# A change to a kernel

A Trainium2 kernel in raw Bass for eight cores. Each change is traced through the code before it is run; then its result is given, and at the end why.

## The inputs

From the reference program:

~~~python
kernel_name = 'mk_sandwich_d1_jaxref_2048_765626'
def setup_inputs(seed: int = 0):
    np.random.seed(seed)
    _w = jnp.asarray
    def _L0_attn_setup():
        import jax, jax.numpy as jnp
        import numpy as np
        D_MODEL = 2048
        N_HEADS = 16
        HEAD_DIM = D_MODEL // N_HEADS
        B, T = (2, 2048)
        key = jax.random.key(seed)
        ks = jax.random.split(key, 9)
        s = 0.02
        x = jax.random.normal(ks[0], (B, T, D_MODEL), dtype=jnp.float32)
        Wq = jax.random.normal(ks[1], (N_HEADS, D_MODEL, HEAD_DIM), dtype=jnp.float32) * s
        bq = jax.random.normal(ks[2], (N_HEADS, HEAD_DIM), dtype=jnp.float32) * s
        Wk = jax.random.normal(ks[3], (N_HEADS, D_MODEL, HEAD_DIM), dtype=jnp.float32) * s
        bk = jax.random.normal(ks[4], (N_HEADS, HEAD_DIM), dtype=jnp.float32) * s
        Wv = jax.random.normal(ks[5], (N_HEADS, D_MODEL, HEAD_DIM), dtype=jnp.float32) * s
        bv = jax.random.normal(ks[6], (N_HEADS, HEAD_DIM), dtype=jnp.float32) * s
        Wo = jax.random.normal(ks[7], (D_MODEL, D_MODEL), dtype=jnp.float32) * s
        bo = jax.random.normal(ks[8], (D_MODEL,), dtype=jnp.float32) * s
        return {'x': x, 'Wq': Wq, 'bq': bq, 'Wk': Wk, 'bk': bk, 'Wv': Wv, 'bv': bv, 'Wo': Wo, 'bo': bo}
    _L0_attn_in = _L0_attn_setup()
    def _L0_ffn_setup():
        import jax, jax.numpy as jnp
        import numpy as np
        EPS = 1e-07
        def per_token_quant_int8(x, eps=EPS):
            absmax = jnp.max(jnp.abs(x), axis=-1, keepdims=True)
            scale = jnp.maximum(absmax, eps) / 127.0
            q = jnp.clip(jnp.round(x / scale), -128, 127).astype(jnp.int8)
            return (q, scale)
        key = jax.random.key(seed)
        k1, k2, k3, k4 = jax.random.split(key, 4)
        B, S, IN, OUT = (4, 4096, 2048, 2048)
        x = jax.random.normal(k1, (B, S, IN), dtype=jnp.float32)
        weight = jax.random.randint(k2, (OUT, IN), -127, 128, dtype=jnp.int32).astype(jnp.int8)
        w_scale = jax.random.uniform(k3, (OUT, 1), dtype=jnp.float32) * 0.01 + 0.0001
        bias = jax.random.normal(k4, (OUT,), dtype=jnp.float32)
        return {'x': x, 'weight': weight, 'w_scale': w_scale, 'bias': bias}
    _L0_ffn_in = _L0_ffn_setup()
    _d = {
        "L0_attn_x": _L0_attn_in["x"],
        "L0_attn_Wq": _L0_attn_in["Wq"],
        "L0_attn_bq": _L0_attn_in["bq"],
        "L0_attn_Wk": _L0_attn_in["Wk"],
        "L0_attn_bk": _L0_attn_in["bk"],
        "L0_attn_Wv": _L0_attn_in["Wv"],
        "L0_attn_bv": _L0_attn_in["bv"],
        "L0_attn_Wo": _L0_attn_in["Wo"],
        "L0_attn_bo": _L0_attn_in["bo"],
        "L0_ffn_weight": _L0_ffn_in["weight"],
        "L0_ffn_w_scale": _L0_ffn_in["w_scale"],
        "L0_ffn_bias": _L0_ffn_in["bias"],
    }
    _x0 = _d["L0_attn_x"]
    _d["L0_attn_x"] = jax.random.normal(jax.random.fold_in(jax.random.key(seed), 1), (4, 4096, 2048), dtype=_x0.dtype)
    del _x0
    return _d
~~~

## The kernel

This version passes the check below. Parts that the changes do not touch are left out, as marked.

~~~python
import contextlib
import numpy as np
import ml_dtypes
import concourse.bass as bass
import concourse.mybir as mybir
from concourse.bass_utils import run_bass_kernel_spmd
F32 = mybir.dt.float32
BF16 = mybir.dt.bfloat16
I8 = mybir.dt.int8
ALU = mybir.AluOpType
AF = mybir.ActivationFunctionType
AX = mybir.AxisListType
LN_EPS = 1e-5
Q_EPS = 1e-7
ROUND = 12582912.0
T, C, H, D = 4096, 2048, 16, 128
NT = T // 128
KC = C // 128
NG = 4
SCALE = float(D) ** -0.5
LAG = 3
RP = 16
SB = 8
V2_AT = 10
class Plan:
    def __init__(self, tiles, chunks, queries, jobs, rounds):
        self.tiles, self.chunks, self.queries, self.jobs = tiles, chunks, queries, jobs
        self.rounds = rounds
        self.NK, self.NC = len(tiles), len(queries)
        self.q0 = queries[0][0]
        self.NQ = sum(n for _, n in queries)
        self.NJ = len(jobs)
        self.job_of = {job: j for j, job in enumerate(jobs)}
        self.last_k = max(j for j, (kind, _) in enumerate(jobs) if kind == "k")
        self.keys = []
# ... lines 36 to 38 left out
        self.steps = [(c, v) + k for c, ks in enumerate(self.keys) for v, k in enumerate(ks)]
        self.N = len(self.steps)
        self.first = [0]
        for ks in self.keys:
            self.first.append(self.first[-1] + len(ks))
        self.groups = [1 if len(ks) < 8 else 4 for ks in self.keys]
        self.masks = [0]
        for k in self.steps:
            self.masks.append(self.masks[-1] + k[4])
        self.ends = [v % SB == SB - 1 or v == len(self.keys[c]) - 1
                     for c, v, *_ in self.steps]
        self.batch = [sum(self.ends[:i]) for i in range(self.N)]
        self.NB = sum(self.ends)
        self.bounds = {}
        for j, (kind, c) in enumerate(jobs):
            if kind == "q":
                self.bounds[j] = ("q", c)
        for r, ks in enumerate(rounds):
            self.bounds[max(self.job_of[("k", c)] for c in ks)] = ("k", r)
        self.round_at = {c: (r, i) for r, ks in enumerate(rounds) for i, c in enumerate(ks)}
        self.done = [min(i for i in range(self.N) if self.filler(i + 1) >= 16 * j + 16)
                     for j in range(self.NJ)]
        self.comb_at = [self.first[c + 1] - 1 + LAG + 4 for c in range(self.NC)]
        taken = {x % self.N for x in self.comb_at}
        self.bound_at = {}
        for j in sorted(self.bounds):
            at = self.done[j] + 3
            while at % self.N in taken:
                at += 1
            taken.add(at % self.N)
            self.bound_at[at] = j
        order = []
        for t in range(self.NK):
# ... lines 72 to 90 left out
        self.misc = {use: n for n, use in enumerate(uses)}
        self.bound_order = [self.bounds[j][1] for j in sorted(self.bounds)
                            if self.bounds[j][0] == "q"]
    def filler(self, i):
        return min(16 * self.NJ, (16 * self.NJ * i + self.N - 3) // (self.N - 2))
    def bound_due(self, g):
        for h in (g // self.N + 1, g // self.N):
            i = g - (h - 1) * self.N
            if 1 <= h < H and i in self.bound_at:
                return h, self.bound_at[i]
        return None
    def comb_due(self, g):
        for h in (g // self.N, g // self.N - 1):
            i = g - h * self.N
            if 0 <= h < H and i in self.comb_at:
                return h, self.comb_at.index(i)
        return None
    def bounded_before(self, h, j):
        kind = self.jobs[j][0]
        before = [(g, i) for g in (h - 1, h) for i in self.bounds
                  if g >= 0 and self.bounds[i][0] == kind and (g, i) < (h, j)]
        return max(before) if before else None
    def xt(self, t, kc):
        a, n = next((a, n) for a, n in self.chunks if a <= t < a + n)
        return a * 128 * KC + kc * n * 128 + (t - a) * 128
    def frees(self, lo, hi):
        of = [j for j, (kind, c) in enumerate(self.jobs)
              for a, n in [(self.queries if kind == "q" else self.chunks)[c]]
              for x, m in self.chunks if x <= a < x + m
              if x * 128 * KC < hi and (x + m) * 128 * KC > lo]
        return max(of) if of else None
PLANS = [
    Plan(list(range(21)),
         [(0, 4), (4, 4), (8, 4), (12, 3), (15, 3), (18, 3)],
         [(0, 4), (4, 4), (8, 4), (12, 3), (15, 3), (18, 3)],
         [("q", 0), ("k", 5), ("k", 4), ("k", 3), ("q", 5), ("q", 4), ("q", 3),
          ("k", 0), ("k", 1), ("k", 2), ("q", 1), ("q", 2)],
         [[5, 4, 3], [0, 1, 2]]),
    Plan(list(range(20, 32)) + list(range(20)),
         [(4 * c, 4) for c in range(8)],
         [(1, 3), (4, 4), (8, 4)],
         [("q", 0), ("k", 7), ("k", 6), ("k", 5), ("k", 4), ("k", 3),
          ("k", 0), ("k", 1), ("k", 2), ("q", 1), ("q", 2)],
         [[7, 6, 5, 4], [3, 0, 1, 2]]),
]
NKM = max(p.NK for p in PLANS)
NQM = max(p.NQ for p in PLANS)
NCM = max(p.NC for p in PLANS)
KQ = max(p.NK + p.NQ for p in PLANS) * 128
SEMS = (["const_in", "cst", "wqk0", "wqk1"]
        + ["wv%d%d" % (s, k) for s in range(2) for k in range(4)] + ["bv%d" % g for g in range(NG)]
        + ["x_in%d" % i for i in range(3)]
        + ["bn_a", "ve_a", "sd_a", "rs_a", "nm_a", "ln_a", "tp_mm", "tp_ev"]
        + ["job_mm", "job_ev"] + ["vs%d" % i for i in range(4)] + ["vl0", "vl1"]
        + ["sq_ok", "misc_mm", "misc_rd", "kr_ok", "km_ok", "bt_ok", "pw_ok", "negb_ok"]
        + ["s_mm", "exp_ok", "mask_ok", "pv_mm", "den_mm", "hi_ok", "lo_ok", "rec_ok", "y_ev"]
        + ["ys%d" % i for i in range(4)]
        + ["wo%d" % i for i in range(4)] + ["w8%d" % i for i in range(4)]
        + ["cc_in", "bo_in", "bo_a", "bo_ok", "yj0", "yj1", "xc0", "xc1", "xc2"]
# ... lines 150 to 152 left out
class Seen:
    def __init__(self, eng, sems):
        self.eng, self.sems, self.top = eng, sems, {}
    def wait_ge(self, name, value):
        if value > self.top.get(name, 0):
            self.top[name] = value
            self.eng.wait_ge(self.sems[name], value)
def build_nc():
# ... lines 161 to 163 left out
    def dram(name, shape, dtype, kind=None):
        return (nc.dram_tensor(name, shape, dtype, kind=kind) if kind else
                nc.dram_tensor(name, shape, dtype)).ap()
# ... lines 167 to 177 left out
    masks_in = dram("masks_in", [128, 2 * 128], BF16, "ExternalInput")
# ... lines 179 to 182 left out
    with contextlib.ExitStack() as top:
        S = {k: top.enter_context(nc.semaphore(k)) for k in SEMS}
        base = 8448
        area = base + 2 * KC * T
        KB = 1024
        def at(name, shape, dtype, off):
            return nc.alloc_sbuf_tensor_at(name, shape, dtype, offset=off)
# ... lines 190 to 192 left out
        ident = at("ident", [128, 128], BF16, small)
# ... lines 194 to 220 left out
        A = area + 3 * KB
# ... lines 222 to 230 left out
        yT = at("yT", [128, 4, 512], BF16, A + 27 * KB)
# ... lines 232 to 234 left out
        lo = at("lo", [128, 512], BF16, A + 49 * KB)
        P = at("P", [128, RP, 512], BF16, A + 50 * KB)
        rb = at("rb", [128, 512], F32, A + 66 * KB)
        x1 = [at("x1_0", [128, C], F32, A), at("x1_1", [128, C], F32, A + 8 * KB),
              at("x1_2", [128, C], F32, A + 16 * KB)]
        wrk = at("wrk", [128, C], F32, A + 24 * KB)
        yj = at("yj", [128, 2, H, 128], BF16, A + 32 * KB)
# ... lines 242 to 244 left out
        qx = at("qx", [128, 2, KC, 128], BF16, A + 56 * KB)
        wsc = at("wsc", [128, C], F32, A + 68 * KB)
        fb = at("fb", [128, C], F32, A + 76 * KB)
        bof = at("bof", [128, C], F32, A)
        bhi = at("bhi", [128, C], BF16, A + 44 * KB)
        with nc.psum_tensor("tp", [128, 4, 1024], BF16) as tp:
            pass
        ps = top.enter_context(nc.psum_tensor("ps", [128, 8, 512], F32))
        S_BANK, Y_BANK, DEN, MISC, JOB = 0, 2, 4, 5, 6
        def xt_cols(pl, t0, n, kc):
            o = pl.xt(t0, kc)
            return xT[:, o:o + n * 128]
        def xt_half(pl, t, u):
            n = (pl.xt(t, 1) - pl.xt(t, 0)) // 128
            o = pl.xt(t, 8 * u)
            first = next(a for a, m in pl.chunks if a <= t < a + m)
            o -= (t - first) * 128
            return xT[:, o:o + 8 * n * 128].rearrange("p (k n) -> p k n", n=n * 128)[
                :, :, (t - first) * 128:(t - first) * 128 + 128]
        def k_cols(pl, h, a, n):
            return kq[h % 2][:, a * 128:(a + n) * 128]
        def q_cols(pl, h, a, n):
            o = (pl.NK + a - pl.q0) * 128
            return kq[h % 2][:, o:o + n * 128]
        def wo_cols(n, kc):
            o = (7 - n) * KC * 512 + kc * 512
            return xT[:, o:o + 512]
        def w8_cols(n, kc):
            o = (3 - n) * KC * 512 + kc * 512
            return xT[:, o:o + 512]
        def tile_order(pl):
            order = [("o", 0)]
            for j in range(1, pl.NQ):
                order += [("o", j), ("f", j - 1)]
            return order + [("f", pl.NQ - 1)]
        def sync_program(sp, pl):
            w = Seen(sp, S)
            NK, NQ, N = pl.NK, pl.NQ, pl.N
            def load_x(t):
                if t >= 3:
                    w.wait_ge("ln_a", t - 2)
                sp.dma_start(out=xin[:, t % 3, :], in_=x_seq[t * 128:(t + 1) * 128, :]
                             ).then_inc(S["x_in%d" % (t % 3)], 16)
            def store_v(g, t):
                n = pl.v_no[(g, t)]
                w.wait_ge("job_ev", pl.job_no[("v", g, t)] + 1)
                sp.dma_start(out=v_g[g, t * 128:(t + 1) * 128, :], in_=vst[:, n % 4, :]
                             ).then_inc(S["vs%d" % (n % 4)], 16)
            def load_bv(g):
                sp.dma_start(out=bvb[:, g * 512:(g + 1) * 512], in_=bv_b[:, g * 512:(g + 1) * 512]
                             ).then_inc(S["bv%d" % g], 16)
            load_x(0)
            sp.dma_start(out=ident[:, :], in_=masks_in[:, 0:128]).then_inc(S["const_in"], 16)
            load_x(1)
            load_bv(0)
            load_x(2)
            sp.dma_start(out=tri[:, :], in_=masks_in[:, 128:256]).then_inc(S["const_in"], 16)
            sp.dma_start(out=bqk[:, :], in_=bqk_cols).then_inc(S["const_in"], 16)
            load_x(3)
            for t in range(NK):
# ... lines 305 to 319 left out
            for h in range(H):
                if h >= 1 and h + 1 < H:
                    load_v(sp, w, pl, h + 1)
                if h == H - 1:
                    w.wait_ge("job_mm", pl.kq_end[H - 1])
                    sp.dma_start(out=wsc[:, :], in_=wsc_b).then_inc(S["cc_in"], 16)
                    sp.dma_start(out=fb[:, :], in_=fbias_b).then_inc(S["cc_in"], 16)
                    w.wait_ge("pv_mm", (H - 1) * N)
                    sp.dma_start(out=bof[0:1, :], in_=bo_row).then_inc(S["bo_in"], 16)
                    sp.dma_start(out=bof[32:33, :], in_=bo_row).then_inc(S["bo_in"], 16)
                for c, (a, m) in enumerate(pl.queries):
                    n = h * pl.NC + c
                    w.wait_ge("y_ev", n + 1)
                    sp.dma_start(
                        out=yt_h[a - pl.q0:a - pl.q0 + m, :, h, :].rearrange("t d q -> d t q"),
                        in_=yT[:, n % 4, 0:m * 128].rearrange("d (t q) -> d t q", q=128)
                        ).then_inc(S["ys%d" % (n % 4)], 16)
            def load_y(j):
                if j >= 2:
                    w.wait_ge("o_mm", 4 * (j - 1))
                for i in range(4):
                    w.wait_ge("ys%d" % i, 16 * len(range(i, H * pl.NC, 4)))
                sp.dma_start(out=yj[:, j % 2, :, :], in_=yt_h[j, :, :, :]
                             ).then_inc(S["yj%d" % (j % 2)], 16)
            def load_xc(j):
                if j >= 3:
                    w.wait_ge("out%d" % (j % 3), 16 * (j // 3))
                if j == 0:
                    w.wait_ge("bo_ok", 1)
                t = pl.q0 + j
                sp.dma_start(out=x1[j % 3][:, :], in_=x_seq[t * 128:(t + 1) * 128, :]
                             ).then_inc(S["xc%d" % (j % 3)], 16)
            load_y(0)
            load_y(1)
            w.wait_ge("y_ev", H * pl.NC)
            load_xc(0)
            load_xc(1)
# ... lines 357 to 370 left out
            for i in range(3):
                w.wait_ge("out%d" % i, 16 * len(range(i, NQ, 3)))
        def load_v(sp, w, pl, h):
            g, p = h // 4, h % 2
            last = max(pl.v_no[(g, t)] for t in range(pl.NK))
            for i in range(4):
                w.wait_ge("vs%d" % i, 16 * len(range(i, last + 1, 4)))
            if h < 2:
                w.wait_ge("job_mm", pl.v_end[2])
            else:
                w.wait_ge("pv_mm", (h - 1) * pl.N)
            sp.dma_start(out=v_sb[p][:, 0:pl.NK, :],
                         in_=v_g[g, 0:pl.NK * 128, (h % 4) * 128:(h % 4) * 128 + 128]
                         .rearrange("(t p) d -> p t d", p=128)).then_inc(S["vl%d" % p], 16)
        def store_out(sp, w, j):
            w.wait_ge("res_ok", j + 1)
            sp.dma_start(out=out_t[j * 128:(j + 1) * 128, :], in_=x1[j % 3][:, :]
                         ).then_inc(S["out%d" % (j % 3)], 16)
        def gpsimd_program(g, pl):
            w = Seen(g, S)
            NC, N = pl.NC, pl.N
            def load_wv(grp, k):
                s = grp % 2
                g.dma_start(out=wv[s][:, 4 * k:4 * k + 4, :],
                            in_=wv_p[grp, :, k * 2048:(k + 1) * 2048]
                            ).then_inc(S["wv%d%d" % (s, k)], 16)
            def load_wqk(h):
                p = 0 if h == 0 else (h - 1) % 2
                if h == 1:
                    w.wait_ge("job_mm", pl.kq_end[0])
                if h == 2:
                    w.wait_ge("job_ev", pl.v_end[3])
                    for i in range(4):
                        w.wait_ge("vs%d" % i, 16 * len(range(i, NG * pl.NK, 4)))
                if h >= 3:
                    w.wait_ge("job_mm", pl.kq_end[h - 2])
                g.dma_start(out=wqk[p][:, 0, :, :], in_=wq_p[h, :, :]).then_inc(S["wqk%d" % p], 16)
                g.dma_start(out=wqk[p][:, 1, :, :], in_=wk_p[h, :, :]).then_inc(S["wqk%d" % p], 16)
# ... lines 409 to 467 left out
        def tensor_program(pe, pl):
            w = Seen(pe, S)
            NK, NQ, NJ, NC, N = pl.NK, pl.NQ, pl.NJ, pl.NC, pl.N
            def transposes(t):
                w.wait_ge("ln_a", t + 1)
                for u in (2 * t, 2 * t + 1):
                    if u >= 4:
                        w.wait_ge("tp_ev", u - 3)
                    for k in range(8):
                        kc = (u % 2) * 8 + k
                        mm = pe.transpose(tp[:, u % 4, k * 128:(k + 1) * 128],
                                          xln[:, t % 2, kc * 128:(kc + 1) * 128], ident[:, :])
                    mm.then_inc(S["tp_mm"], 1)
            def open_job(job):
                if job >= 2:
                    w.wait_ge("job_ev", job - 1)
                return JOB + job % 2
            def v_job(grp, t):
                b = open_job(pl.job_no[("v", grp, t)])
                w.wait_ge("tp_ev", 2 * t + 2)
                for kc in range(KC):
                    w.wait_ge("wv%d%d" % (grp % 2, kc // 4), 16 * (grp // 2 + 1))
                    mm = pe.matmul(ps[:, b, :], xt_cols(pl, t, 1, kc), wv[grp % 2][:, kc, :],
                                   start=(kc == 0), stop=(kc == KC - 1))
                mm.then_inc(S["job_mm"], 1)
            def kq_matmul(h, m):
                j, kc = m // 16, m % 16
                kind, c = pl.jobs[j]
                a, n = (pl.queries if kind == "q" else pl.chunks)[c]
                p = 0 if h == 0 else (h - 1) % 2
                job = pl.job_no[("kq", h, j)]
                if kc == 0:
                    open_job(job)
                    w.wait_ge("wqk%d" % p, 32 * ((h + 1) // 2 + 1 if p == 0 else h // 2))
                mm = pe.matmul(ps[:, JOB + job % 2, 0:n * 128],
                               wqk[p][:, 0 if kind == "q" else 1, kc, :],
                               xt_cols(pl, a, n, kc), start=(kc == 0), stop=(kc == 15))
                if kc == 15:
                    mm.then_inc(S["job_mm"], 1)
            def open_misc(*use):
                if pl.misc[use] >= 1:
                    w.wait_ge("misc_rd", pl.misc[use])
            def bound_sums(h, j):
                kind, i = pl.bounds[j]
                w.wait_ge("sq_ok", h * NJ + j + 1)
                open_misc("bound", h, j)
                if kind == "q":
# ... lines 515 to 524 left out
            def scores(s):
                h, i = s // N, s % N
                c, v, kt, q0, _ = pl.steps[i]
                a, n = pl.queries[c]
                if v == 0:
                    j = max(pl.job_of[("q", c)], pl.last_k)
                    w.wait_ge("job_ev", pl.job_no[("kq", h, j)] + 1)
                if s >= 2:
                    w.wait_ge("exp_ok", s - 1)
                pe.matmul(ps[:, S_BANK + s % 2, q0 * 128:n * 128], k_cols(pl, h, kt, 1),
                          q_cols(pl, h, a + q0, n - q0), start=True, stop=True
                          ).then_inc(S["s_mm"], 1)
            def values(s):
                h, i = s // N, s % N
# ... lines 539 to 541 left out
                if masked:
                    w.wait_ge("mask_ok", h * pl.masks[N] + pl.masks[i + 1])
                else:
                    w.wait_ge("exp_ok", s + 1)
                if v == 0:
                    w.wait_ge("vl%d" % (h % 2), 16 * (h // 2 + 1))
                    if n >= 2:
                        w.wait_ge("y_ev", n - 1)
                pe.matmul(ps[:, Y_BANK + n % 2, q0 * 128:m], v_sb[h % 2][:, kt, :],
                          P[:, s % RP, q0 * 128:m], start=(v == 0),
                          stop=(v == len(pl.keys[c]) - 1)).then_inc(S["pv_mm"], 1)
            def sums(s):
                h, i = s // N, s % N
                c, v = pl.steps[i][:2]
                m = 128 * pl.queries[c][1]
                n, gr = h * NC + c, pl.groups[c]
                if v < SB and n >= 1:
                    w.wait_ge("lo_ok", n)
                for u in range(v - v % SB, v + 1):
                    q0, q = pl.keys[c][u][1], u % gr
                    mm = pe.matmul(ps[32 * q:32 * q + 32, DEN, q0 * 128:m], ones[:, 0:32],
                                   P[:, (s - v + u) % RP, q0 * 128:m],
                                   start=(u < gr), stop=(u >= len(pl.keys[c]) - gr))
                mm.then_inc(S["den_mm"], 1)
            def combine(h, c):
                sel = sel1 if pl.groups[c] == 1 else sel4
                m = 128 * pl.queries[c][1]
                w.wait_ge("lo_ok", h * NC + c + 1)
                open_misc("comb", h, c)
                pe.matmul(ps[:, MISC, 0:m], sel[:, :], hi[:, 0:m], start=True, stop=False)
                pe.matmul(ps[:, MISC, 0:m], sel[:, :], lo[:, 0:m], start=False, stop=True
                          ).then_inc(S["misc_mm"], 1)
            w.wait_ge("const_in", 48)
            transposes(0)
            for t in range(NK):
                if t + 1 < NK:
# ... lines 578 to 581 left out
            for t in range(V2_AT):
                v_job(1, t)
            w.wait_ge("cst", 1)
            for j in range(NJ):
                for kc in range(KC):
# ... lines 587 to 594 left out
            for s in range(H * N + LAG + 5):
                h, i = s // N, s % N
                if s < H * N:
                    scores(s)
                    if h + 1 < H:
                        for m in range(pl.filler(i), pl.filler(i + 1)):
                            kq_matmul(h + 1, m)
                if pl.comb_due(s):
                    combine(*pl.comb_due(s))
# ... lines 604 to 606 left out
                if 0 <= u < H * N:
                    values(u)
                    if pl.ends[u % N]:
                        sums(u)
            w.wait_ge("bo_ok", 1)
            for kind, j in tile_order(pl):
                if kind == "o":
# ... lines 614 to 619 left out
                    if j == 0:
                        w.wait_ge("y_ev", H * NC)
                    for n in range(4):
                        w.wait_ge("wo%d" % n, 64)
# ... lines 624 to 641 left out
        def scalar_program(a, pl):
            w = Seen(a, S)
            NK, NQ, NC, N = pl.NK, pl.NQ, pl.NC, pl.N
# ... lines 645 to 658 left out
                    a.activation(xt_half(pl, t, u % 2),
                                 tp[:, u % 4, :].rearrange("p (k n) -> p k n", n=128), AF.Copy
                                 ).then_inc(S["tp_ev"], 1)
            for s in range(H * N):
                h, i = s // N, s % N
                c, v, _, q0, _ = pl.steps[i]
                m = 128 * pl.queries[c][1]
                if v == 0:
                    w.wait_ge("negb_ok", h * NC + pl.bound_order.index(c) + 1)
                w.wait_ge("s_mm", s + 1)
                if s < RP:
                    for r in range(4):
                        w.wait_ge("vs%d" % r, 16 * len(range(r, NG * NK, 4)))
                else:
                    r = s - RP
                    w.wait_ge("pv_mm", r + 1)
                    w.wait_ge("den_mm", (r // N) * pl.NB + pl.batch[r % N] + 1)
                k = (h % 2) * NC + c
                a.activation(P[:, s % RP, q0 * 128:m], ps[:, S_BANK + s % 2, q0 * 128:m],
                             AF.Exp, bias=negb[:, k:k + 1], scale=SCALE).then_inc(S["exp_ok"], 1)
            def deviation(i):
                w.wait_ge("ve_c", i + 1)
                if i >= 1:
                    w.wait_ge("rs_c", i)
                a.activation(c_sd[:, :], c_ve[:, :], AF.Sqrt).then_inc(S["sd_c"], 1)
            def quantize(j):
                w.wait_ge("rc_ok", j + 1)
                a.activation(wrk[:, :], wrk[:, :], AF.Identity, bias=rnd[:, :],
                             scale=d_rc[:, j % 2:j % 2 + 1]).then_inc(S["qt_ok"], 1)
            def last_norm(j, i):
                deviation(i)
                w.wait_ge("nm_c", i + 1)
                w.wait_ge("fb_ok", j + 1)
                a.activation(fo[:, :], fo[:, :], AF.Identity, bias=c_nm[:, i % 4:i % 4 + 1],
                             scale=c_rs[:, i % 4:i % 4 + 1]).then_inc(S["ln4"], 1)
# ... lines 694 to 718 left out
        def vector_program(v, pl):
            w = Seen(v, S)
            NK, NQ, NJ, NC, N = pl.NK, pl.NQ, pl.NJ, pl.NC, pl.N
# ... lines 722 to 757 left out
            def x_stats(t):
                w.wait_ge("x_in%d" % (t % 3), 16 * (t // 3 + 1))
                if t >= 1:
                    w.wait_ge("nm_a", t)
                if t >= 4:
                    w.wait_ge("ln_a", t - 3)
                norm_of(xin[:, t % 3, :], t, "a")
            def v_out(grp, t):
                n, job = pl.v_no[(grp, t)], pl.job_no[("v", grp, t)]
                w.wait_ge("job_mm", job + 1)
                w.wait_ge("bv%d" % grp, 16)
                if n >= 4:
                    w.wait_ge("vs%d" % (n % 4), 16 * (n // 4))
                v.tensor_tensor(vst[:, n % 4, :], ps[:, JOB + job % 2, :],
                                bvb[:, grp * 512:(grp + 1) * 512], ALU.add
                                ).then_inc(S["job_ev"], 1)
# ... lines 774 to 790 left out
            def bound_max(h, j):
                kind, i = pl.bounds[j]
                use = pl.misc[("bound", h, j)]
                w.wait_ge("misc_mm", use + 1)
                if kind == "q":
                    m = 128 * pl.queries[i][1]
                    n = h * NC + pl.bound_order.index(i)
                    if n >= NC:
                        w.wait_ge("bt_ok", n - NC + 1)
                    v.tensor_reduce(qm[:, i:i + 1], ps[:, MISC, 0:m], AX.X, ALU.max
                                    ).then_inc(S["misc_rd"], 1)
                    return
                m = 128 * pl.chunks[pl.rounds[i][0]][1]
                v.tensor_reduce(kr[:, i:i + 1], ps[:, MISC, 0:m], AX.X, ALU.max
                                ).then_inc(S["misc_rd"], 1)
                if i == 0:
                    return
                w.wait_ge("misc_rd", use + 1)
                v.tensor_tensor(km1[:, :], kr[:, 0:1], kr[:, 1:2], ALU.max).then_inc(S["kr_ok"], 1)
                w.wait_ge("kr_ok", 3 * h + 1)
                for q in range(4):
                    last = v.tensor_copy(kq4[0:32, q:q + 1], km1[32 * q:32 * q + 32, :])
                last.then_inc(S["kr_ok"], 1)
                w.wait_ge("kr_ok", 3 * h + 2)
                v.tensor_reduce(kq4[32:64, 0:1], kq4[0:32, :], AX.X, ALU.max
                                ).then_inc(S["kr_ok"], 1)
                w.wait_ge("kr_ok", 3 * h + 3)
                if h >= 2:
                    w.wait_ge("bt_ok", (h - 1) * NC)
                for q in range(4):
                    v.tensor_copy(km[32 * q:32 * q + 32, h % 2:h % 2 + 1], kq4[32:64, 0:1]
                                  ).then_inc(S["km_ok"], 1)
            def mask(s):
                h, i = s // N, s % N
                _, _, _, q0, masked = pl.steps[i]
                if not masked:
                    return
                w.wait_ge("exp_ok", s + 1)
                blk = P[:, s % RP, q0 * 128:q0 * 128 + 128]
                v.tensor_tensor(blk, blk, tri[:, :], ALU.mult).then_inc(S["mask_ok"], 1)
            def split_sums(h, c):
                n, r, m = h * NC + c, 32 * pl.groups[c], 128 * pl.queries[c][1]
                w.wait_ge("den_mm", h * pl.NB + pl.batch[pl.first[c + 1] - 1] + 1)
                if n >= 1:
                    w.wait_ge("misc_mm", pl.misc[("comb", (n - 1) // NC, (n - 1) % NC)] + 1)
                v.tensor_copy(hi[0:r, 0:m], ps[0:r, DEN, 0:m]).then_inc(S["hi_ok"], 1)
                w.wait_ge("hi_ok", n + 1)
                v.tensor_tensor(lo[0:r, 0:m], ps[0:r, DEN, 0:m], hi[0:r, 0:m], ALU.subtract
                                ).then_inc(S["lo_ok"], 1)
            def invert(h, c, part):
                n, m = h * NC + c, 128 * pl.queries[c][1]
                use = pl.misc[("comb", h, c)]
                if part == 0:
                    w.wait_ge("misc_mm", use + 1)
                    if n >= 1:
                        w.wait_ge("y_ev", n)
                    v.reciprocal(rb[:, 0:m // 2], ps[:, MISC, 0:m // 2]).then_inc(S["rec_ok"], 1)
                    return
                v.reciprocal(rb[:, m // 2:m], ps[:, MISC, m // 2:m]).then_inc(S["misc_rd"], 1)
                w.wait_ge("rec_ok", n + 1)
                w.wait_ge("misc_rd", use + 1)
                w.wait_ge("pv_mm", h * N + pl.first[c + 1])
                if n >= 4:
                    w.wait_ge("ys%d" % (n % 4), 16 * (n // 4))
                v.tensor_tensor(yT[:, n % 4, 0:m], ps[:, Y_BANK + n % 2, 0:m], rb[:, 0:m], ALU.mult
                                ).then_inc(S["y_ev"], 1)
            def split_bias():
                w.wait_ge("bo_in", 32)
                w.wait_ge("sq_ok", H * NJ)
                w.wait_ge("s_mm", (H - 1) * N)
                w.wait_ge("misc_mm", max(n for use, n in pl.misc.items()
                                         if use[:2] == ("bound", H - 1)) + 1)
                v.memset(bohl[:, :], 0.0).then_inc(S["bo_a"], 1)
                v.tensor_copy(bhi[32:33, :], bof[32:33, :]).then_inc(S["bo_a"], 1)
                w.wait_ge("bo_a", 4)
                v.tensor_copy(bohl[0:1, :], bof[0:1, :])
                v.tensor_tensor(bohl[32:33, :], bof[32:33, :], bhi[32:33, :], ALU.subtract
                                ).then_inc(S["bo_ok"], 1)
            for t in range(3):
                x_stats(t)
# ... lines 871 to 873 left out
                    x_stats(t + 3)
                if t >= V2_AT:
                    v_out(1, t)
            w.wait_ge("const_in", 48)
            w.wait_ge("ln_a", NK)
            w.wait_ge("tp_mm", 2 * NK)
            v.memset(hi[:, :], 0.0)
            v.memset(lo[:, :], 0.0)
# ... lines 882 to 892 left out
            for i in range(4):
                w.wait_ge("vs%d" % i, 16 * len(range(i, NG * NK, 4)))
            for s in range(H * N + LAG + 8):
                if 1 <= s <= H * N:
# ... lines 897 to 905 left out
                    invert(*pl.comb_due(s - 2), 1)
                if s >= 1 and pl.bound_due(s - 1):
                    bound_max(*pl.bound_due(s - 1))
                if pl.comb_due(s + 3):
                    split_sums(*pl.comb_due(s + 3))
                if s == (H - 1) * N + 40:
                    split_bias()
            def quant_scale(j):
                w.wait_ge("ln3", j + 1)
                v.tensor_reduce(d_am[:, :], wrk[:, :], AX.X, ALU.max, apply_absolute_value=True
                                ).then_inc(S["am_ok"], 1)
                w.wait_ge("am_ok", j + 1)
                v.tensor_scalar(insc[:, j:j + 1], d_am[:, :], Q_EPS, r127[:, :], ALU.max,
                                ALU.mult).then_inc(S["sc_ok"], 1)
                w.wait_ge("sc_ok", j + 1)
                v.reciprocal(d_rc[:, j % 2:j % 2 + 1], insc[:, j:j + 1]).then_inc(S["rc_ok"], 1)
            def quant_out(j):
                w.wait_ge("qt_ok", j + 1)
                if j >= 1:
                    w.wait_ge("qx%d" % ((j - 1) % 2), 16 * ((j - 1) // 2 + 1))
                v.tensor_scalar(qn[:, :], wrk[:, :], ROUND, None, ALU.subtract
                                ).then_inc(S["qn_ok"], 1)
            def f_out(j, n):
                w.wait_ge("f_mm", 4 * j + n + 1)
                if j >= 1 and n == 0:
                    w.wait_ge("res_ok", j)
                v.scalar_tensor_tensor(fo[:, n * 512:(n + 1) * 512], ps[:, 4 + n, :],
                                       insc[:, j:j + 1], wsc[:, n * 512:(n + 1) * 512],
                                       ALU.mult, ALU.mult).then_inc(S["f_ev"], 1)
            def finish(j, i):
                w.wait_ge("fb_ok", j + 1)
                w.wait_ge("nm_c", i)
                norm_of(fo[:, :], i, "c")
                w.wait_ge("ln4", j + 1)
                v.tensor_tensor(x1[j % 3][:, :], fo[:, :], x1[j % 3][:, :], ALU.add
                                ).then_inc(S["res_ok"], 1)
            w.wait_ge("y_ev", H * NC)
            w.wait_ge("cc_in", 32)
            w.wait_ge("exp_ok", H * N)
            w.wait_ge("pv_mm", H * N)
            w.wait_ge("den_mm", H * pl.NB)
            i = 0
            for j in range(NQ + 1):
# ... lines 949 to 980 left out
        def sync(sp):
            even = sp.value_load(place) == 0
            with sp.If(even):
                sync_program(sp, PLANS[0])
            with sp.Else():
                sync_program(sp, PLANS[1])
        def gpsimd(g):
            even = g.value_load(place) == 0
            with g.If(even):
                gpsimd_program(g, PLANS[0])
            with g.Else():
                gpsimd_program(g, PLANS[1])
        def tensor(pe):
            even = pe.value_load(place) == 0
            with pe.If(even):
                tensor_program(pe, PLANS[0])
            with pe.Else():
                tensor_program(pe, PLANS[1])
        def scalar(a):
            even = a.value_load(place) == 0
            with a.If(even):
                scalar_program(a, PLANS[0])
            with a.Else():
                scalar_program(a, PLANS[1])
        def vector(v):
            even = v.value_load(place) == 0
            with v.If(even):
                vector_program(v, PLANS[0])
            with v.Else():
                vector_program(v, PLANS[1])
# ... lines 1011 to 1017 left out
def make_in_maps(x, Wq, bq, Wk, bk, Wv, bv, Wo, bo, w8, w_scale, fbias):
    bf = ml_dtypes.bfloat16
    B = x.shape[0]
    def per_head(w):
        return np.ascontiguousarray(
            w.reshape(H, KC, 128, D).transpose(0, 2, 1, 3).reshape(H, 128, C))
    def per_group(w):
        return np.ascontiguousarray(
            w.reshape(KC, 128, 4, 512).transpose(2, 1, 0, 3).reshape(4, 128, KC * 512))
# ... lines 1027 to 1038 left out
    for core in range(2 * B):
# ... lines 1040 to 1050 left out
def assemble_out(results, B):
    out = np.empty((B, T, C), np.float32)
    for core in range(2 * B):
        b, h = divmod(core, 2)
        pl = PLANS[h]
        o = np.asarray(results[core]["out"])
        for j in range(pl.NQ):
            t = pl.tiles[pl.q0 + j]
            out[b, t * 128:(t + 1) * 128, :] = o[j * 128:(j + 1) * 128, :]
    return out
_NC_CACHE = {}
def kernel(L0_attn_x, L0_attn_Wq, L0_attn_bq, L0_attn_Wk, L0_attn_bk,
# ... lines 1063 to 1065 left out
    B = x.shape[0]
# ... lines 1067 to 1079 left out
~~~

## The check

Each version is built for the chip and then run in the instruction-level simulator with its race detector on. The run must end, and the outputs must be finite and agree with the reference within bounds. A version can fail by a data race, a semaphore race, a deadlock, NaN or inf, wrong values, a read of memory that it has not written, or a refusal by the build. The simulator fills memory that was never written with NaN and refuses most reads of bytes that still belong to an earlier tile.

## Change 1, to the kernel above

~~~diff
--- before.py
+++ after.py
@@ -20,12 +20,12 @@
 SCALE = float(D) ** -0.5
 LAG = 3
 RP = 16
-SB = 8
+SB = 10
 V2_AT = 10
 class Plan:
-    def __init__(self, tiles, chunks, queries, jobs, rounds):
+    def __init__(self, tiles, chunks, queries, jobs, rounds, copies):
         self.tiles, self.chunks, self.queries, self.jobs = tiles, chunks, queries, jobs
-        self.rounds = rounds
+        self.rounds, self.copies = rounds, copies
         self.NK, self.NC = len(tiles), len(queries)
         self.q0 = queries[0][0]
         self.NQ = sum(n for _, n in queries)
@@ -41,13 +41,17 @@
         self.first = [0]
         for ks in self.keys:
             self.first.append(self.first[-1] + len(ks))
-        self.groups = [1 if len(ks) < 8 else 4 for ks in self.keys]
+        self.groups = [1 if ks[1][1] else 4 for ks in self.keys]
         self.masks = [0]
         for k in self.steps:
             self.masks.append(self.masks[-1] + k[4])
-        self.ends = [v % SB == SB - 1 or v == len(self.keys[c]) - 1
-                     for c, v, *_ in self.steps]
-        self.batch = [sum(self.ends[:i]) for i in range(self.N)]
+        self.batch, self.begin, self.ends = [], [], []
+        for ks in self.keys:
+            size = -(-len(ks) // -(-len(ks) // SB))
+            for v in range(len(ks)):
+                self.batch.append(sum(self.ends))
+                self.begin.append(v - v % size)
+                self.ends.append(v % size == size - 1 or v == len(ks) - 1)
         self.NB = sum(self.ends)
         self.bounds = {}
         for j, (kind, c) in enumerate(jobs):
@@ -56,16 +60,31 @@
         for r, ks in enumerate(rounds):
             self.bounds[max(self.job_of[("k", c)] for c in ks)] = ("k", r)
         self.round_at = {c: (r, i) for r, ks in enumerate(rounds) for i, c in enumerate(ks)}
-        self.done = [min(i for i in range(self.N) if self.filler(i + 1) >= 16 * j + 16)
+        cost = [1 + 2 * (queries if kind == "q" else chunks)[c][1]
+                for kind, c in jobs for _ in range(KC)]
+        room = [8 + queries[c][1] - q0 for c, _, _, q0, _ in self.steps[:-2]]
+        self.filler = [0]
+        for i in range(1, self.N + 1):
+            due, m = sum(cost) * sum(room[:i]), self.filler[-1]
+            while m < len(cost) and sum(cost[:m + 1]) * sum(room) <= due:
+                m += 1
+            self.filler.append(m)
+        self.done = [min(i for i in range(self.N) if self.filler[i + 1] >= 16 * j + 16)
                      for j in range(self.NJ)]
-        self.comb_at = [self.first[c + 1] - 1 + LAG + 4 for c in range(self.NC)]
-        taken = {x % self.N for x in self.comb_at}
+        self.split_at, self.comb_at = [], []
+        last = LAG + 6
+        for c in range(self.NC):
+            end = self.first[c + 1] - 1
+            self.split_at.append(max(end + LAG + 1, last + 1))
+            self.comb_at.append(max(self.split_at[-1] + 3, last + 5))
+            last = self.comb_at[-1]
+        taken = {(x + d) % self.N for x in self.comb_at for d in (-2, -1, 0, 1, 2, 3)}
         self.bound_at = {}
         for j in sorted(self.bounds):
             at = self.done[j] + 3
             while at % self.N in taken:
                 at += 1
-            taken.add(at % self.N)
+            taken |= {at % self.N, (at + 1) % self.N}
             self.bound_at[at] = j
         order = []
         for t in range(self.NK):
@@ -91,8 +110,6 @@
         self.misc = {use: n for n, use in enumerate(uses)}
         self.bound_order = [self.bounds[j][1] for j in sorted(self.bounds)
                             if self.bounds[j][0] == "q"]
-    def filler(self, i):
-        return min(16 * self.NJ, (16 * self.NJ * i + self.N - 3) // (self.N - 2))
     def bound_due(self, g):
         for h in (g // self.N + 1, g // self.N):
             i = g - (h - 1) * self.N
@@ -104,6 +121,18 @@
             i = g - h * self.N
             if 0 <= h < H and i in self.comb_at:
                 return h, self.comb_at.index(i)
+        return None
+    def split_due(self, g):
+        for h in (g // self.N, g // self.N - 1):
+            i = g - h * self.N
+            if 0 <= h < H and i in self.split_at:
+                return h, self.split_at.index(i)
+        return None
+    def copy_due(self, g):
+        for h in (g // self.N, g // self.N - 1):
+            i = g - h * self.N - LAG
+            if self.copies and 0 <= h < H and i in self.first[1:]:
+                return h, self.first.index(i) - 1
         return None
     def bounded_before(self, h, j):
         kind = self.jobs[j][0]
@@ -119,31 +148,30 @@
               for x, m in self.chunks if x <= a < x + m
               if x * 128 * KC < hi and (x + m) * 128 * KC > lo]
         return max(of) if of else None
+EVEN = [(0, 3), (3, 3), (6, 3), (9, 4), (13, 4), (17, 4)]
 PLANS = [
-    Plan(list(range(21)),
-         [(0, 4), (4, 4), (8, 4), (12, 3), (15, 3), (18, 3)],
-         [(0, 4), (4, 4), (8, 4), (12, 3), (15, 3), (18, 3)],
+    Plan(list(range(21)), EVEN, EVEN,
          [("q", 0), ("k", 5), ("k", 4), ("k", 3), ("q", 5), ("q", 4), ("q", 3),
           ("k", 0), ("k", 1), ("k", 2), ("q", 1), ("q", 2)],
-         [[5, 4, 3], [0, 1, 2]]),
+         [[5, 4, 3], [0, 1, 2]], True),
     Plan(list(range(20, 32)) + list(range(20)),
          [(4 * c, 4) for c in range(8)],
          [(1, 3), (4, 4), (8, 4)],
          [("q", 0), ("k", 7), ("k", 6), ("k", 5), ("k", 4), ("k", 3),
           ("k", 0), ("k", 1), ("k", 2), ("q", 1), ("q", 2)],
-         [[7, 6, 5, 4], [3, 0, 1, 2]]),
+         [[7, 6, 5, 4], [3, 0, 1, 2]], False),
 ]
 NKM = max(p.NK for p in PLANS)
 NQM = max(p.NQ for p in PLANS)
 NCM = max(p.NC for p in PLANS)
 KQ = max(p.NK + p.NQ for p in PLANS) * 128
-SEMS = (["const_in", "cst", "wqk0", "wqk1"]
+SEMS = (["id_in", "const_in", "cst", "wqk0", "wqk1"]
         + ["wv%d%d" % (s, k) for s in range(2) for k in range(4)] + ["bv%d" % g for g in range(NG)]
         + ["x_in%d" % i for i in range(3)]
         + ["bn_a", "ve_a", "sd_a", "rs_a", "nm_a", "ln_a", "tp_mm", "tp_ev"]
         + ["job_mm", "job_ev"] + ["vs%d" % i for i in range(4)] + ["vl0", "vl1"]
         + ["sq_ok", "misc_mm", "misc_rd", "kr_ok", "km_ok", "bt_ok", "pw_ok", "negb_ok"]
-        + ["s_mm", "exp_ok", "mask_ok", "pv_mm", "den_mm", "hi_ok", "lo_ok", "rec_ok", "y_ev"]
+        + ["s_mm", "exp_ok", "mask_ok", "pv_mm", "den_mm", "hi_ok", "lo_ok", "rec_ok", "yc_ok", "y_ev"]
         + ["ys%d" % i for i in range(4)]
         + ["wo%d" % i for i in range(4)] + ["w8%d" % i for i in range(4)]
         + ["cc_in", "bo_in", "bo_a", "bo_ok", "yj0", "yj1", "xc0", "xc1", "xc2"]
@@ -235,6 +263,8 @@
         lo = at("lo", [128, 512], BF16, A + 49 * KB)
         P = at("P", [128, RP, 512], BF16, A + 50 * KB)
         rb = at("rb", [128, 512], F32, A + 66 * KB)
+        even = PLANS[0].NK * 256
+        ysb = [at("ysb%d" % p, [128, 512], F32, A + 8 * KB * p + even) for p in range(2)]
         x1 = [at("x1_0", [128, C], F32, A), at("x1_1", [128, C], F32, A + 8 * KB),
               at("x1_2", [128, C], F32, A + 16 * KB)]
         wrk = at("wrk", [128, C], F32, A + 24 * KB)
@@ -294,7 +324,7 @@
                 sp.dma_start(out=bvb[:, g * 512:(g + 1) * 512], in_=bv_b[:, g * 512:(g + 1) * 512]
                              ).then_inc(S["bv%d" % g], 16)
             load_x(0)
-            sp.dma_start(out=ident[:, :], in_=masks_in[:, 0:128]).then_inc(S["const_in"], 16)
+            sp.dma_start(out=ident[:, :], in_=masks_in[:, 0:128]).then_inc(S["id_in"], 16)
             load_x(1)
             load_bv(0)
             load_x(2)
@@ -546,7 +576,7 @@
                 if v == 0:
                     w.wait_ge("vl%d" % (h % 2), 16 * (h // 2 + 1))
                     if n >= 2:
-                        w.wait_ge("y_ev", n - 1)
+                        w.wait_ge("yc_ok" if pl.copies else "y_ev", n - 1)
                 pe.matmul(ps[:, Y_BANK + n % 2, q0 * 128:m], v_sb[h % 2][:, kt, :],
                           P[:, s % RP, q0 * 128:m], start=(v == 0),
                           stop=(v == len(pl.keys[c]) - 1)).then_inc(S["pv_mm"], 1)
@@ -555,9 +585,9 @@
                 c, v = pl.steps[i][:2]
                 m = 128 * pl.queries[c][1]
                 n, gr = h * NC + c, pl.groups[c]
-                if v < SB and n >= 1:
+                if pl.begin[i] == 0 and n >= 1:
                     w.wait_ge("lo_ok", n)
-                for u in range(v - v % SB, v + 1):
+                for u in range(pl.begin[i], v + 1):
                     q0, q = pl.keys[c][u][1], u % gr
                     mm = pe.matmul(ps[32 * q:32 * q + 32, DEN, q0 * 128:m], ones[:, 0:32],
                                    P[:, (s - v + u) % RP, q0 * 128:m],
@@ -571,7 +601,7 @@
                 pe.matmul(ps[:, MISC, 0:m], sel[:, :], hi[:, 0:m], start=True, stop=False)
                 pe.matmul(ps[:, MISC, 0:m], sel[:, :], lo[:, 0:m], start=False, stop=True
                           ).then_inc(S["misc_mm"], 1)
-            w.wait_ge("const_in", 48)
+            w.wait_ge("id_in", 16)
             transposes(0)
             for t in range(NK):
                 if t + 1 < NK:
@@ -597,7 +627,7 @@
                 if s < H * N:
                     scores(s)
                     if h + 1 < H:
-                        for m in range(pl.filler(i), pl.filler(i + 1)):
+                        for m in range(pl.filler[i], pl.filler[i + 1]):
                             kq_matmul(h + 1, m)
                 if pl.comb_due(s):
                     combine(*pl.comb_due(s))
@@ -659,6 +689,13 @@
                     a.activation(xt_half(pl, t, u % 2),
                                  tp[:, u % 4, :].rearrange("p (k n) -> p k n", n=128), AF.Copy
                                  ).then_inc(S["tp_ev"], 1)
+            def copy_values(h, c):
+                n, m = h * NC + c, 128 * pl.queries[c][1]
+                w.wait_ge("pv_mm", h * N + pl.first[c + 1])
+                if n >= 2:
+                    w.wait_ge("y_ev", n - 1)
+                a.activation(ysb[n % 2][:, 0:m], ps[:, Y_BANK + n % 2, 0:m], AF.Copy
+                             ).then_inc(S["yc_ok"], 1)
             for s in range(H * N):
                 h, i = s // N, s % N
                 c, v, _, q0, _ = pl.steps[i]
@@ -676,6 +713,11 @@
                 k = (h % 2) * NC + c
                 a.activation(P[:, s % RP, q0 * 128:m], ps[:, S_BANK + s % 2, q0 * 128:m],
                              AF.Exp, bias=negb[:, k:k + 1], scale=SCALE).then_inc(S["exp_ok"], 1)
+                if pl.copy_due(s):
+                    copy_values(*pl.copy_due(s))
+            for s in range(H * N, H * N + LAG + 1):
+                if pl.copy_due(s):
+                    copy_values(*pl.copy_due(s))
             def deviation(i):
                 w.wait_ge("ve_c", i + 1)
                 if i >= 1:
@@ -849,9 +891,14 @@
                 v.reciprocal(rb[:, m // 2:m], ps[:, MISC, m // 2:m]).then_inc(S["misc_rd"], 1)
                 w.wait_ge("rec_ok", n + 1)
                 w.wait_ge("misc_rd", use + 1)
-                w.wait_ge("pv_mm", h * N + pl.first[c + 1])
                 if n >= 4:
                     w.wait_ge("ys%d" % (n % 4), 16 * (n // 4))
+                if pl.copies:
+                    w.wait_ge("yc_ok", n + 1)
+                    v.tensor_tensor(yT[:, n % 4, 0:m], ysb[n % 2][:, 0:m], rb[:, 0:m], ALU.mult
+                                    ).then_inc(S["y_ev"], 1)
+                    return
+                w.wait_ge("pv_mm", h * N + pl.first[c + 1])
                 v.tensor_tensor(yT[:, n % 4, 0:m], ps[:, Y_BANK + n % 2, 0:m], rb[:, 0:m], ALU.mult
                                 ).then_inc(S["y_ev"], 1)
             def split_bias():
@@ -874,7 +921,7 @@
                     x_stats(t + 3)
                 if t >= V2_AT:
                     v_out(1, t)
-            w.wait_ge("const_in", 48)
+            w.wait_ge("const_in", 32)
             w.wait_ge("ln_a", NK)
             w.wait_ge("tp_mm", 2 * NK)
             v.memset(hi[:, :], 0.0)
@@ -906,8 +953,8 @@
                     invert(*pl.comb_due(s - 2), 1)
                 if s >= 1 and pl.bound_due(s - 1):
                     bound_max(*pl.bound_due(s - 1))
-                if pl.comb_due(s + 3):
-                    split_sums(*pl.comb_due(s + 3))
+                if pl.split_due(s):
+                    split_sums(*pl.split_due(s))
                 if s == (H - 1) * N + 40:
                     split_bias()
             def quant_scale(j):
~~~

### Trace

1. The hunks, in order.
 - `SB` goes from 8 to 10. `Plan` gains `copies`.
 - `groups` is chosen by `ks[1][1]`. `batch`, `begin` and `ends` come from equal batches.
 - `filler` becomes a weighted list, and `done` indexes it. New `split_at`, `comb_at` and a wider `taken` place the MISC and DEN work.
 - `split_due` and `copy_due` are new. The even plan's chunks become 3,3,3,4,4,4.
 - `id_in` and `yc_ok` are new semaphores. `ysb` is two fp32 [128, 512] buffers at `A + 8 * KB * p + even`.
 - Ident increments `id_in`; PE waits on `id_in` 16 and the vector waits on `const_in` 32.
 - `values` waits on `yc_ok` in the even plan. `sums` uses `begin`.
 - The scalar engine gains `copy_values`, from a Y bank to `ysb`. `invert` reads `ysb` in the even plan. The vector loop uses `split_due`.

2. Batches and the P ring. Causal key counts for the even plan are taken as 3, 6, 9, 13, 17, 21 (N = 69); the lines building `keys` are left out. Sizes are 3, 6, 9, 7, 9, 7. With odd counts 24, 28, 32 the sizes are 8, 10, 8. The longest batch is 10. Does exp(s) wait for a batch that PE reaches too late? Slot r = s-16 lies in a batch ending by r+9 = s-7, and its `sums` is issued at PE iteration s-4, before `values(s)` at s+3 and `scores(s+2)`. The range `range(pl.begin[i], v + 1)` covers exactly that batch, so no cycle arises and no P slot is reused early.

3. Groups. Chunk 1 of the even plan has 6 keys. If the diagonal keys come last, q0 is 0,0,0,0,1,2, so `ks[1][1]` is 0 and there are four groups. Each 32-partition stripe gets its start matmul for u = 0..3 over all columns. Each stripe is its own quadrant, and the Trainium skill's PSUM page says zero regions are per bank and quadrant, so the starts do not clear each other. Chunk 0 has q0 = 1 at key 1 and uses one group. Fine under that order.

4. `filler`. Does the list reach every matmul? At i = N-2, `sum(room[:i])` is the whole room, so m reaches `len(cost)` = 16·NJ. The list has N+1 entries; the greatest index used is N. `done` reads up to index N as well.

5. Splits and combines, even plan. Chunk ends are 2, 8, 17, 30, 47, 68.
 - c0: split 10, combine 14. c1: 15, 19. c2: 21, 24.
 - c3: 34, 37. c4: 51, 54. c5: 72, 75, which is 6 in the next head.
 - `sums` of c1 comes at PE iteration 11 and waits `lo_ok` for c0, split at vector 10 on a DEN batch from PE iteration 5.
 - Split c1 at vector 15 waits for the combine at PE 14. Split c0 of the next head, at 10, follows combine 6.
 No backward wait is seen. The exact MISC order depends on a partly hidden `uses` list.

6. `id_in` and `const_in`. Ident is the only data the PE transposes take from these loads; 16 is its full increment. `const_in` now totals 32 for `tri` and `bqk`, which matches the vector's wait. Other users would be in left-out lines.

7. `copy_values` order. `copy_due` fires at g = h·69 + first[c+1] + 3, so c0 at 6, c1 at 12, c2 at 21, c3 at 34, c4 at 51, c5 at 72.
 - c0's copy waits `pv_mm` 3, incremented at PE iteration 5.
 - `values` of c2 (step 9, PE 12) waits `yc_ok` 1, given after exp(6).
 - c1 in a later head waits for `y_ev` of the previous c5, whose second `invert` part is at 75+2, or 8 in this head. The copy is at 12.
 - The tail loop runs g = H·N to H·N+3, which includes the last c5 copy at 16·69+3 = H·N+3.
 The Y bank is released only by the copy's completion, and `ysb[n % 2]` is rewritten only after `y_ev` n-1. The hand-offs among PE, scalar and vector hold. ScalarE may read fp32 PSUM and write SBUF, so the operands are legal.

8. What else lives where `ysb` was placed? `even` is 21·256 = 5376 bytes. `ysb[0]` therefore covers A+5376 to A+7424, and `ysb[1]` A+13568 to A+15616. The definition of `v_sb` is left out; the offset suggests the tail of each head buffer beyond 21 tiles. The other printed tensors from A are `x1_0`, `x1_1` and `bof = at("bof", [128, C], F32, A)`. `bof` spans C·4 = 8192 bytes, A to A+8192, so it contains all of `ysb[0]`: elements 1344 to 1855 of its rows.

9. When is `bof` alive? In `sync_program` at h = 15: `w.wait_ge("pv_mm", (H - 1) * N)`, then the DMAs into `bof[0:1, :]` and `bof[32:33, :]`. They are full rows, on partitions 0 and 32. The vector reads both rows in `split_bias`, at s = 15·69 + 40. Before the change only head 14's finished `v_sb[0]` was assumed there; head 15 uses parity 1.

10. When does head 15 use `ysb[0]`? n = 90 + c, so c0, c2 and c4 have even n. Their copies write all 128 partitions, after exp at 15·69 + 6, + 21 and + 51.
 - c0's copy waits `pv_mm` 15·69+3 and `y_ev` 89.
 - The bias DMAs have `pv_mm` 15·69 and, by the sync queue's earlier stores for head 14, `y_ev` 90, from vector iteration 15·69 + 8.
 Does either side wait for the other? The scalar never waits on `bo_in` in the printed loop, and its `pv_mm` and `y_ev` 89 are not produced by anything behind `bo_in`. The only printed `bo_in` wait is the vector's at +40. Sync does not wait for `yc_ok` or for `y_ev` 91 before issuing. So the DMA write of partitions 0 and 32 and the copy's write of the same bytes are unordered.

11. Other pairs from the same overlap. The vector's multiply for n = 90 reads `ysb[0]` at about +16 with no wait on `bo_in`, against the same DMA. The copy for n = 92, at +21, writes over bias elements that `split_bias` reads at +40. Every schedule that orders the DMA before that copy corrupts the bias; a late DMA corrupts y. The detector meets the unordered pair first.

12. `ysb[1]` against head 15: `bof` ends at A+8192, and `x1_1` is loaded only after `w.wait_ge("y_ev", H * pl.NC)`. That part closes, as does `x1_0`.

13. Weighing: batches, filler, splits and the new semaphore chain hold on the printed lines. The overlap of `ysb[0]` with `bof` in the last head of the even plan is fixed by printed offsets and has no ordering wait on any schedule. A data race between the bias DMA and the scalar copy (or the vector read) is the expected first failure.

Verdict before the run: it fails with a data race (chance of passing: 4 in 100).

### Result

The version failed with a data race.

~~~text
RaceCondition: Single-core race (core 0)
READ(ysb0_92) without proper synchronization with prior op WRITE(bof_105) that updates bo_in to 16, but this READ only waited on bo_in >= 0. The prior op is SDMA packets on HWDGE queue of SP (qSPDynamicHW) engines 0 (#220 on engine 0).
Prior Instruction I-561 :  SP DMACopy out=[dt.float32@bof_105_set:[[2048, 1], [1, 2048]]] in=[dt.float32@bo_row_set:[[2048, 1], [1, 2048]]] queue=qSPDynamicHW mode=Copy oob_is_err=True cce_op=AluOpType.bypass single_packet=False ant_dge_precooked=True  update:S[bo_in]+=16
Current Instruction I-42003 : DVE TensorTensor out=[dt.bfloat16@yT_85_set+1024:[[2048, 128], [1, 384]]] in=[dt.float32@ysb0_92_set:[[512, 128], [1, 384]], dt.float32@rb_91_set:[[512, 128], [1, 384]]] op=AluOpType.mult  update:S[y_ev]++1
  Fil
~~~

## Trying a fix

Step 11 found this pair: `yT` offset 1024 is slot 2 and 384 columns are chunk 0, so I-42003 is n = 90, racing I-561. `bof` needs bytes apart from `ysb`; `wsc`'s serve, already released by `job_mm`, if `wsc` loads after `bo_ok`. The message is cut after "Fil".

~~~diff
--- before.py
+++ after.py
@@ -276,5 +276,5 @@
         wsc = at("wsc", [128, C], F32, A + 68 * KB)
         fb = at("fb", [128, C], F32, A + 76 * KB)
-        bof = at("bof", [128, C], F32, A)
+        bof = at("bof", [128, C], F32, A + 68 * KB)
         bhi = at("bhi", [128, C], BF16, A + 44 * KB)
         with nc.psum_tensor("tp", [128, 4, 1024], BF16) as tp:
@@ -353,5 +353,4 @@
                 if h == H - 1:
                     w.wait_ge("job_mm", pl.kq_end[H - 1])
-                    sp.dma_start(out=wsc[:, :], in_=wsc_b).then_inc(S["cc_in"], 16)
                     sp.dma_start(out=fb[:, :], in_=fbias_b).then_inc(S["cc_in"], 16)
                     w.wait_ge("pv_mm", (H - 1) * N)
@@ -377,4 +376,5 @@
                 if j == 0:
                     w.wait_ge("bo_ok", 1)
+                    sp.dma_start(out=wsc[:, :], in_=wsc_b).then_inc(S["cc_in"], 16)
                 t = pl.q0 + j
                 sp.dma_start(out=x1[j % 3][:, :], in_=x_seq[t * 128:(t + 1) * 128, :]
~~~

`bof` now ends at A + 76 KB, where `fb` starts, and touches no `ysb` byte. `bo_ok` follows the last bias read and precedes the `wsc` load. `cc_in` still totals 32, and the vector waits for it only after producing `bo_ok` and every `y_ev`, so no cycle arises. The left-out epilogue and the odd plan could still hide a second fault, but the printed orders make passing likely. Chance of passing: 85 in 100.

The patched version passed the check.

The run confirms that separate bytes for `bof`, and `wsc` loaded behind `bo_ok`, cure the race within the check; the patched version was not run on a chip. The change stays whole. Given up is the overlap of the `wsc` load with head 15: it now follows the last `y_ev`. The wait on `pv_mm` before the bias DMAs, apparently set for the old place, is kept. That `job_mm` frees the new place rests on the kernel's own `wsc` load; earlier holders are left out. Chunks 1 and 2 are 384 columns wide too, so n = 86 of head 14 also fits slot 2 and that width; sync's wait for `y_ev` 90 puts it before the DMA, which leaves n = 90.

## Why change 1 failed

The rule, from the message and the code: an engine's access to bytes that a DMA writes must be ordered, by waits or explicit drains, directly or through a chain, to finish before the DMA is issued or to start after the DMA's completion, which its semaphore shows at its full count. Before the change there was no `ysb`, and `invert` read the Y bank. On a chip (not run), the Trainium skill's architecture page calls unsynchronised access a real hazard: bias data can enter y, or a copy can overwrite the bias before `split_bias`.

The trace in hindsight. The forecast was right. Steps 8, 9 and 11 decided it: the byte overlap, the bias load in head 15 and the missing wait; step 11 named the very read reported, n = 90 at about +16. Step 13 put the scalar copy first and the vector read in brackets; the message names the vector read. Step 10 is probably wrong for c0's copy. If the diagonal keys come last and the vector masks step 7 before the multiply at +8 (both in left-out lines), `y_ev` 90 comes after exp(7) of head 15, and the scalar engine issues that copy before exp(7). The copy then precedes the DMA, which fits the message: the read at +16 is reported, although this copy must run before it. The copy for n = 92 has no such order.

Recounted: ends 2, 8, 17, 30, 47, 68; combines 14, 19, 24, 37, 54, 75; copies 6, 12, 21, 34, 51, 72; elements 1344 to 1855. All hold. One clause of step 11 is too strong: "a late DMA corrupts y" holds only if the DMA lands between a copy and its multiply. One that lands after the multiply for n = 92, at about +26, likely corrupts neither y nor the bias, since `split_bias` at +40 waits `bo_in` 32 and c4's copy comes at about +51. The forecast of a race does not rest on that clause.

Steps 2 and 3 rested on the hidden `keys`, step 5 on the hidden `uses`, step 8 on the hidden `v_sb`. The patched version leaves the batches, fillers, splits and copies unchanged, so its pass settles those doubts for the check only.

To carry over. When a new buffer is placed by hand, list every tensor whose byte range overlaps it, and for each one check what orders its accesses with the new writes and reads, directly or through a chain of waits. Look hardest at the last head, where later-phase data arrives early.
